# A change to a kernel

A Trainium2 kernel in raw Bass. Each change is traced through the code before it is run; then its result is given, and at the end why.

## The reference

~~~python
import numpy as np
import jax
import jax.numpy as jnp
def _softmax(x, axis=-1):
    return jax.nn.softmax(x, axis=axis)
def _gelu(x):
    return jax.nn.gelu(x, approximate=True)
def _silu(x):
    return jax.nn.silu(x)
def _sigmoid(x):
    return jax.nn.sigmoid(x)
def _layernorm(x, axis=-1, eps=1e-05):
    m = jnp.mean(x, axis=axis, keepdims=True)
    v = jnp.var(x, axis=axis, keepdims=True)
    return (x - m) / jnp.sqrt(v + eps)
def _scatter_add(tgt, idx, src, axis=0):
    return tgt.at[idx].add(src)
def _segment_sum(src, seg, n):
    return jax.ops.segment_sum(src, seg, n)
kernel_name = 'mk_recurrent_d1_jaxref_r4_da2846'
def setup_inputs(seed: int=0):
    np.random.seed(seed)
    _w = jnp.asarray
    def _L0_attn_setup():
        import jax, jax.numpy as jnp
        import numpy as np
        D_IN = 512
        D_OUT = 512
        NUM_HEADS = 16
        HEAD_DIM = D_OUT // NUM_HEADS
        BLOCK_SIZE = 512
        BATCH = 4
        key = jax.random.key(seed)
        k_x, k_q, k_k, k_v, k_o = jax.random.split(key, 5)
        scale = 1.0 / np.sqrt(D_IN)
        return {'x': jax.random.normal(k_x, (BATCH, BLOCK_SIZE, D_IN), dtype=jnp.float32), 'Wq': jax.random.normal(k_q, (D_OUT, D_IN), dtype=jnp.float32) * scale, 'Wk': jax.random.normal(k_k, (D_OUT, D_IN), dtype=jnp.float32) * scale, 'Wv': jax.random.normal(k_v, (D_OUT, D_IN), dtype=jnp.float32) * scale, 'Wo': jax.random.normal(k_o, (D_OUT, D_OUT), dtype=jnp.float32) * scale}
    _L0_attn_in = _L0_attn_setup()
    def _L0_ffn_setup():
        import jax, jax.numpy as jnp
        import numpy as np
        B, S, D, H = (4, 512, 512, 2048)
        def fwht(x):
            orig_shape = x.shape
            n = orig_shape[-1]
            x = x.reshape(-1, n)
            h = 1
            while h < n:
                xb = x.reshape(-1, n // (2 * h), 2, h)
                a = xb[:, :, 0, :]
                b = xb[:, :, 1, :]
                x = jnp.stack([a + b, a - b], axis=2).reshape(-1, n)
                h *= 2
            scale = jnp.asarray(1.0 / np.sqrt(n), dtype=x.dtype)
            return (x * scale).reshape(orig_shape)
        key = jax.random.key(seed)
        kx, k1, k2, k3 = jax.random.split(key, 4)
        x = jax.random.normal(kx, (B, S, D), dtype=jnp.float32)
        W1 = jax.random.normal(k1, (H, D), dtype=jnp.float32) * (1.0 / np.sqrt(D))
        W2 = jax.random.normal(k2, (D, H), dtype=jnp.float32) * (1.0 / np.sqrt(H))
        W3 = jax.random.normal(k3, (H, D), dtype=jnp.float32) * (1.0 / np.sqrt(D))
        return {'x': x, 'W1': W1, 'W2': W2, 'W3': W3}
    _L0_ffn_in = _L0_ffn_setup()
    _d = {'L0_attn_x': _L0_attn_in['x'], 'L0_attn_Wq': _L0_attn_in['Wq'], 'L0_attn_Wk': _L0_attn_in['Wk'], 'L0_attn_Wv': _L0_attn_in['Wv'], 'L0_attn_Wo': _L0_attn_in['Wo'], 'L0_ffn_W1': _L0_ffn_in['W1'], 'L0_ffn_W2': _L0_ffn_in['W2'], 'L0_ffn_W3': _L0_ffn_in['W3']}
    _x0 = _d['L0_attn_x']
    _d['L0_attn_x'] = jax.random.normal(jax.random.fold_in(jax.random.key(seed), 1), (2, 1024, 512), dtype=_x0.dtype)
    del _x0
    return _d
def reference(L0_attn_x, L0_attn_Wq, L0_attn_Wk, L0_attn_Wv, L0_attn_Wo, L0_ffn_W1, L0_ffn_W2, L0_ffn_W3):
    def _L0_attn_ref(x, Wq, Wk, Wv, Wo):
        import jax, jax.numpy as jnp
        import numpy as np
        D_IN = 512
        D_OUT = 512
        NUM_HEADS = 16
        HEAD_DIM = D_OUT // NUM_HEADS
        BLOCK_SIZE = 512
        BATCH = 4
        b, t, _ = x.shape
        def proj(W):
            return (x @ W.T).reshape(b, t, NUM_HEADS, HEAD_DIM).transpose(0, 2, 1, 3)
        q, k, v = (proj(Wq), proj(Wk), proj(Wv))
        scores = jnp.einsum('bhqd,bhkd->bhqk', q, k) / jnp.sqrt(jnp.float32(HEAD_DIM))
        causal = jnp.triu(jnp.ones((t, t), dtype=bool), k=1)
        scores = jnp.where(causal, -jnp.inf, scores)
        attn = jax.nn.softmax(scores, axis=-1)
        ctx = jnp.einsum('bhqk,bhkd->bhqd', attn, v)
        ctx = ctx.transpose(0, 2, 1, 3).reshape(b, t, D_OUT)
        return ctx @ Wo.T
    def _L0_ffn_ref(x, W1, W2, W3):
        import jax, jax.numpy as jnp
        import numpy as np
        B, S, D, H = (4, 512, 512, 2048)
        def fwht(x):
            orig_shape = x.shape
            n = orig_shape[-1]
            x = x.reshape(-1, n)
            h = 1
            while h < n:
                xb = x.reshape(-1, n // (2 * h), 2, h)
                a = xb[:, :, 0, :]
                b = xb[:, :, 1, :]
                x = jnp.stack([a + b, a - b], axis=2).reshape(-1, n)
                h *= 2
            scale = jnp.asarray(1.0 / np.sqrt(n), dtype=x.dtype)
            return (x * scale).reshape(orig_shape)
        up_gate = jnp.einsum('bsd,hd->bsh', x, W1)
        up_lin = jnp.einsum('bsd,hd->bsh', x, W3)
        hidden = jax.nn.silu(up_gate) * up_lin
        hidden = fwht(hidden)
        out = jnp.einsum('bsh,dh->bsd', hidden, W2)
        return out
    x = L0_attn_x
    xn = _layernorm(x, axis=-1)
    s = _L0_attn_ref(xn, L0_attn_Wq, L0_attn_Wk, L0_attn_Wv, L0_attn_Wo)
    g = _silu(_L0_ffn_ref(xn, L0_ffn_W1, L0_ffn_W2, L0_ffn_W3))
    x = x + s * g
    return x
_drawn_inputs = setup_inputs
def setup_inputs(seed=0):
    import zlib
    import numpy as np
    out = dict(_drawn_inputs(seed))
    spreads = {}
    factors = {}
    for name, (base, spread) in spreads.items():
        noise = np.random.default_rng([zlib.crc32(name.encode()), seed]).standard_normal(out[name].shape)
        drawn = base * np.exp(spread * noise) if base else spread * noise
        out[name] = jnp.asarray(drawn.astype(out[name].dtype))
    for name, factor in factors.items():
        out[name] = (out[name] * factor).astype(out[name].dtype)
    return out
~~~

## The kernel

This version passes the check below. Parts that the changes do not touch are left out, as marked.

~~~python
import concourse.bass as bass
from concourse import mybir
from contextlib import ExitStack
import itertools
F32 = mybir.dt.float32
F32R = mybir.dt.float32r
F16 = mybir.dt.float16
BF16 = mybir.dt.bfloat16
ALU = mybir.AluOpType
ACT = mybir.ActivationFunctionType
AX = mybir.AxisListType
P = 128
B, S, D = 2, 1024, 512
HID = 2048
NH, DH = 16, 32
KT = D // P
JT = HID // P
NT = S // P
W = 512
NC = S // W
TPC = W // P
SCALE = float(DH) ** -0.5
# ... lines 23 to 28 stand in the diff
W2_SQUARES = {10: ((0, 0), (0, 1)), 11: ((0, 2), (0, 3))}
W2_SQUARES_OF_V = {5: ((1, 0), (1, 1)), 6: ((1, 2), (1, 3))}
# ... lines 31 to 35 left out
STACK = 3 * DH
# ... lines 37 to 39 left out
NS = len(STEPS)
NP = NS // 2
MAX_ORDER = [7, 0, 5, 1, 6, 2, 4, 3]
NE = 2
SLOTS = NH * NS
DRAIN = 6
CT_AT = 0
FFN_PRE = 8
# ... lines 48 to 55 left out
CTX_AT = [7, 10, 15]
# ... lines 57 to 65 left out
NB = 4
GROUPS = 4
LAST_SLAB_AT = 4
GMM = 3 * KT
FFN_SHARE = [4, 5, 4, 3, 5, 3, 4, 4, 4, 3, 5, 4]
X_PARTS = [(0, 1), (1, 2), (2, 3), (3, 4), (4, 6), (6, 8)]
# ... lines 72 to 74 left out
SCAN_AFTER = {10: (1,), 13: (2, 3)}
SQUARES_AFTER = {8: (0,), 13: (1,)}
SQUARES_OF_V = {4: (2,), 5: (3,)}
SCAN_FIRST, SCAN_GROUP = 4, 2
SPLIT_WK_AFTER, ROOT_AFTER = 1, 2
BUSY_FIRST, BUSY_LAST = 42, 6
STATS_AT = [(0, 1), (1, 1)]
NORM_AT = [(1, 0), (2, 0)]
FFN_ALL = NH * GROUPS * GMM
def ffn_upto(g):
    even, last = SLOTS - NS, SLOTS + 2
    if g < even:
        return FFN_PRE + (g + 1) // NS * GROUPS * GMM + sum(FFN_SHARE[:(g + 1) % NS])
    done = FFN_PRE + even * GROUPS * GMM // NS
# ... lines 89 to 96 stand in the diff
    with ctx:
        def sb(name, shape, dt, stack=ctx):
            return stack.enter_context(nc.sbuf_tensor(name, shape, dt))
        def bank(name, banks=1):
            return ctx.enter_context(nc.psum_tensor(name, [P, banks, W], F32))
        def sem(name):
            return ctx.enter_context(nc.semaphore(name))
# ... lines 104 to 116 left out
        stats = sb("stats", [P, NT, 6], F32)
        mv = sb("mv", [P, NT, 2], F32)
# ... lines 119 to 124 stand in the diff
            hidden = sb("hidden", [P, JT, S], F32, r)
        w_hi = [sb(f"w{m}_hi", [P, KT, D], F32R) for m in range(2)]
        w_lo = [sb(f"w{m}_lo", [P, KT, D], F32R) for m in range(2)]
        wv_abs_r = sb("wv_abs_r", [P, KT, D], F32R)
        wv_hi = sb("wv_hi", [P, KT, D], F16)
        wv_lo = sb("wv_lo", [P, KT, D], F16)
        wht_in = [sb(f"wht_in{i}", [P, JT, P], F32) for i in range(2)]
# ... lines 132 to 138 stand in the diff
            widths = [min(W, (c + 1) * W - k * P) for c, k in STEPS]
            with ExitStack() as q:
                xt_hi = sb("xt_hi", [P, KT, S], F32R, q)
                xt_lo = sb("xt_lo", [P, KT, S], F32R, q)
            p_hi = [sb(f"p_hi{u}", [P, widths[2 * u] + widths[2 * u + 1]], F16, r) for u in range(NP)]
            p_lo = [sb(f"p_lo{u}", [P, widths[2 * u] + widths[2 * u + 1]], F16, r) for u in range(NP)]
            squares = sb("squares", [P, 2 * D], F16, r)
            expd = [sb(f"expd{i}", [P, 2 * W], F32, r) for i in range(NE)]
            sb("room_after_p", [P, 4 * KT * S - 2 * sum(widths) - 2 * D - 4 * NE * W], F16, r)
# ... lines 148 to 157 stand in the diff
            x16_hi = sb("x16_hi", [P, KT, S], F16, r)
# ... lines 159 to 166 stand in the diff
            scan = sb("scan", [P, 2, D], F32, r)
# ... lines 168 to 174 stand in the diff
        sb("room_after_g_hi0", [P, JT // 2, D], F16)
        g_lo = [sb("g_lo0", [P, JT // 2, D], F16)]
        sb("room_after_g_lo0", [P, JT // 2, D], F16)
        ct_hi = [sb(f"ct_hi{i}", [P, KT, P], F32R) for i in range(2)]
        ct_lo = [sb(f"ct_lo{i}", [P, KT, P], F32R) for i in range(2)]
# ... lines 180 to 186 stand in the diff
        h_lo = [sb(f"h_lo{i}", [P, JT // 2, P], F16) for i in range(2)]
        x_in = [sb(f"x_in{i}", [P, D], F32) for i in range(2)]
        y = [sb(f"y{i}", [P, D], F32) for i in range(2)]
        F = [bank("f0"), bank("f1")]
        S_PAIR = bank("s", 2)
        SB = [S_PAIR[:, i:i + 1, :] for i in range(2)]
        M = bank("m", 2)
        X = bank("xs")
        O = bank("o")
        const_ready = sem("const_ready")
        had_in = sem("had_in")
        phase_done = sem("phase_done")
        x_loaded = [sem(f"x_loaded{i}") for i in range(len(X_PARTS))]
        weight_in = [sem(f"weight_in{i}") for i in range(5)]
        w2_in = [sem(f"w2_in{i}") for i in range(5)]
        split_hi, split_lo = sem("split_hi"), sem("split_lo")
        stats_done, mv_done, var_done, sqrt_done, newton = (
            sem(n) for n in ("stats_done", "mv_done", "var_done", "sqrt_done", "newton"))
# ... lines 205 to 210 stand in the diff
        wo_in, wo_hi_done, wo_lo_done = sem("wo_in"), sem("wo_hi_done"), sem("wo_lo_done")
        qk_stored = [sem(f"qk_stored{i}") for i in range(NB)]
        wht_loaded = [sem(f"wht_loaded{i}") for i in range(2)]
        wht_step, wht_stored = sem("wht_step"), sem("wht_stored")
        ones_ready, ssq_ready = sem("ones_ready"), sem("ssq_ready")
        stack_in = [sem(f"stack_in{i}") for i in range(3)]
        max_ps, max_done, mt_ps, m_hi_done, m_lo_done, m_in = (
            sem(n) for n in ("max_ps", "max_done", "mt_ps", "m_hi_done", "m_lo_done", "m_in"))
        scores_ps, exp_done, mask_done, p_hi_done, p_lo_done, pv_done = (
            sem(n) for n in ("scores_ps", "exp_done", "mask_done", "p_hi_done", "p_lo_done", "pv_done"))
        max_begun, mask_begun = sem("max_begun"), sem("mask_begun")
        o_copied, rden_done, sum_done, ctx_done = (
            sem(n) for n in ("o_copied", "rden_done", "sum_done", "ctx_done"))
# ... lines 224 to 228 left out
        ct_ps, ct_hi_done, ct_lo_done, attn_ps, attn_done = (
            sem(n) for n in ("ct_ps", "ct_hi_done", "ct_lo_done", "attn_ps", "attn_done"))
        w2_sum, w2_sum_ps, g_scale_step = sem("w2_sum"), sem("w2_sum_ps"), sem("g_scale_step")
        had_ready, w2_hi_done, w2_lo_done = sem("had_ready"), sem("w2_hi_done"), sem("w2_lo_done")
        had_ps, g_hi_done, g_lo_done, g_stored = (
            sem(n) for n in ("had_ps", "g_hi_done", "g_lo_done", "g_stored"))
        g_in = [sem(f"g_in{i}") for i in range(2)]
        h_hi_done = [sem(f"h_hi_done{i}") for i in range(2)]
        h_lo_done = [sem(f"h_lo_done{i}") for i in range(2)]
        h_used = [sem(f"h_used{i}") for i in range(2)]
        silu_t, silu_s = sem("silu_t"), sem("silu_s")
        silu_a = [sem(f"silu_a{i}") for i in range(2)]
        x_again = [sem(f"x_again{i}") for i in range(2)]
# ... lines 242 to 248 stand in the diff
        def weights_loaded(b, i):
            return (b * len(range(i % 5, NQ, 5)) + i // 5 + 1) * 16
# ... lines 251 to 253 left out
        def after(e, s, count):
            if count > 0:
                e.wait_ge(s, count)
# ... lines 257 to 260 left out
        QK_GROUPS = ([(c, m, o) for c in range(NC - 1) for m in range(2) for o in range(KT)]
# ... lines 262 to 266 left out
        def group_bank(g):
            return (F[0], O if g < NQK else SB[0], X if g < NQK else O, F[1])[g % 4][:, 0, :]
# ... lines 269 to 286 left out
        def x16_no(b, t):
            return b * NT + X16_ORDER.index(t) + 1
        def score_cols(c, k):
            need, end = max(c * W, k * P), (c + 1) * W
            return min(need, end - 2 * P), need, end
        def max_parts(t):
            half = (t + 1) * P // 2
            if t >= TPC:
                return M[:].rearrange("p b w -> p (b w)")[:, W - half:W + half], [(0, half), (half, 2 * half)]
            return X[:, 0, 0:(t + 1) * P], [(0, (t + 1) * P)]
        def masked_by_matmul(n, t):
            return 0 < n < NH and t not in MASK_ON_DVE
        def ct_bank(t):
# ... lines 300 to 305 stand in the diff
        def stacks_loaded(n):
            b, j = divmod(n, NH)
# ... lines 308 to 315 stand in the diff
        def masks_upto(n, u):
            return n * (NT // 2) + sum(masked_pair(i) for i in range(u + 1))
        def pair_widths(u):
            return widths[2 * u + 1], widths[2 * u]
# ... lines 320 to 322 left out
        def pair_bank(u):
            w1, w0 = pair_widths(u)
            return S_PAIR[:].rearrange("p b w -> p (b w)")[:, W - w1:W + w0]
# ... lines 326 to 335 left out
        for q in range(0, SLOTS, TPC):
            at = min(q // NS * NS + CTX_AT[q % NS // TPC], SLOTS + 2)
# ... lines 338 to 346 left out
        def _(sp):
            begin_at_one(sp, *y_stored)
# ... lines 349 to 354 stand in the diff
                xv = x[b].rearrange("(t p) d -> p t d", p=P)
                def load_part(i):
                    at = slice(*X_PARTS[i])
                    sp.dma_start(xb[:, at, :], xv[:, at, :]).then_inc(x_loaded[i], 16)
# ... lines 359 to 378 left out
            def project(b):
# ... lines 380 to 385 left out
                    load_slab(1)
# ... lines 387 to 394 stand in the diff
                    if b == 0:
# ... lines 396 to 399 left out
                    if g == FIRST_STACK:
                        for i in range(NB):
                            sp.wait_ge(qk_stored[i], (b * (NQK // NB) + (FIRST_HEAD_GROUP - i) // NB + 1) * QK_STORES)
# ... lines 403 to 407 left out
                for i in range(NB):
                    sp.wait_ge(qk_stored[i], (b + 1) * (NQK // NB) * QK_STORES)
                load_w13(b * NH + 1)
                store_maxima(b * NH)
            def scan_w13(t):
                if t > SCAN_FIRST:
# ... lines 414 to 419 stand in the diff
            def load_w13(n):
                after(sp, w13_lo_done, 4 * n)
# ... lines 422 to 433 stand in the diff
                    n = n0 + j
                    if j + 2 < NH:
                        after(sp, scores_ps, n * NP)
# ... lines 437 to 462 left out
            def tail(b):
                if b == 0:
                    for a in range(0, JT, 2):
# ... lines 466 to 469 left out
                        half, at = divmod(a, JT // 2)
# ... lines 471 to 512 left out
        def _(pool):
# ... lines 514 to 524 left out
            def slab_step(s, st, half, part):
# ... lines 526 to 547 left out
                if n > 1:
                    at = (slice(None), slice(part * n // 2, (part + 1) * n // 2))
                    o, a, c = dv[at][:, :, half, :], sv[at][:, :, 0, :], sv[at][:, :, 1, :]
                else:
                    at = slice(part * h * P // 2, (part + 1) * h * P // 2)
# ... lines 553 to 565 left out
            def w13_low(n, piece):
                pool.wait_ge(w13_hi_done, 2 * n + piece // 2 + 1)
                at = (slice(None), piece // 2, slice(piece % 2 * (D // 2), (piece % 2 + 1) * (D // 2)))
# ... lines 569 to 585 left out
            def heads(b):
                for j in range(NH):
# ... lines 588 to 601 left out
                    for part in range(2):
                        if n < LAST_SLAB_AT - 1:
                            late_steps(1)
                        of = j - LAST_SLAB_AT
# ... lines 606 to 608 left out
            for b in range(B):
                if b > 0:
                    pool.wait_ge(h_used[1], 1 + b * NT)
                pool.memset(vparts[:, :, :, 2 * DH:VN], 1.0).then_inc(ones_ready, 1)
                if b == 0:
# ... lines 614 to 619 stand in the diff
                for piece in range(4):
                    w13_low(b * NH, piece)
# ... lines 622 to 625 left out
        @block.scalar
        def _(act):
# ... lines 628 to 633 stand in the diff
            def root(b, half):
                c = slice(half * TPC, (half + 1) * TPC)
                act.wait_ge(var_done, 2 * b + half + 1)
                act.activation(std[:, c], var[:, c], ACT.Sqrt).then_inc(sqrt_done, 1)
            def xt(b, t):
# ... lines 639 to 641 left out
                act.activation(xt_hi[:, :, t * P:(t + 1) * P], xt_bank(t).rearrange("p (k c) -> p k c", k=KT),
                               ACT.Copy).then_inc(xt_hi_done, 1)
            def x16(b, t):
                act.wait_ge(xt_lo_done, b * NT + t + 1)
                act.activation(x16_hi[:, :, t * P:(t + 1) * P], xt_bank(t).rearrange("p (k c) -> p k c", k=KT),
                               ACT.Copy, scale=X_TOP).then_inc(x16_hi_done, 1)
            def project(b):
                def qk(g):
# ... lines 650 to 657 stand in the diff
                        split_weight(b, i)
# ... lines 659 to 669 stand in the diff
                        xt(b, t)
                    if g - 1 in WV_AT:
# ... lines 672 to 700 left out
            def scale_w13(n, m):
# ... lines 702 to 704 left out
                act.activation(w13[:, m, :], w13[:, m, :], ACT.Copy, scale=w13_scale[:, n % NH:n % NH + 1]
                               ).then_inc(w13_scaled, 1)
            def exp(q):
                u = q % NP
                act.wait_ge(scores_ps, q + 1)
                after(act, p_lo_done, q - NE + 1)
                act.activation(expd[q % NE][:, 0:sum(pair_widths(u))], pair_bank(u), ACT.Exp).then_inc(exp_done, 1)
            def probs_hi(q):
                n, u = divmod(q, NP)
                act.wait_ge(exp_done, q + 1)
                if masked_pair(u):
                    act.wait_ge(mask_done, masks_upto(n, u))
                after(act, pv_done, (n - 1) * NS + 2 * u + 2)
                act.activation(p_hi[u][:], expd[q % NE][:, 0:sum(pair_widths(u))], ACT.Copy
                               ).then_inc(p_hi_done, 1)
            def copy_o(n, c):
                act.wait_ge(pv_done, n * NS + (NS if c else TPC))
# ... lines 722 to 732 left out
            def w13_squares(n):
# ... lines 734 to 738 left out
                act.activation(scan_tile(n) if n else w13_hi[0][:], scan_tile(n), ACT.Square,
                               accum_out=w13_ssq[:, n:n + 1]).then_inc(w13_sum, 1)
            def w2_squares(slab, piece):
# ... lines 742 to 752 left out
                if slab < 2:
                    act.activation(SB[1][:, 0, :], v[:, piece * W:(piece + 1) * W], ACT.Square,
                                   accum_out=w2_ssq[:, column:column + 1]).then_inc(w2_sum, 1)
                else:
                    act.activation(squares[:], v[:, piece * 2 * D:(piece + 1) * 2 * D], ACT.Square,
                                   scale=1.0 if slab == 2 else 4.0,
                                   accum_out=w2_ssq[:, column:column + 1]).then_inc(w2_sum, 1)
            def w13_high(n, m):
                after(act, ffn_ps, (n - 1) * GROUPS)
                act.wait_ge(w13_scaled, 2 * n + m + 1)
                act.activation(w13_hi[n % 2][:, m, :], w13[:, m, :], ACT.Copy).then_inc(w13_hi_done, 1)
            def maxima_hi(n):
                act.wait_ge(mt_ps, n + 1)
                if n - 1 in SUM_PLAN:
                    act.wait_ge(w13_sum_ps, SUM_PLAN[n - 1] + 1)
# ... lines 768 to 774 stand in the diff
                act.wait_ge(split_lo, split_no(b, NQ))
                for i in range(NB):
                    act.wait_ge(qk_stored[i], (b + 1) * (NQK // NB) * QK_STORES)
# ... lines 778 to 809 left out
            def tail(b):
# ... lines 811 to 828 left out
                for t in range(NT):
                    if t >= 1:
                        attn_copy(t - 1)
                    if t < NT:
# ... lines 833 to 836 left out
                        if b == 0:
                            for a in (2 * t, 2 * t + 1):
                                act.wait_ge(had_ps, a + 1)
                                act.activation(g_hi[a // (JT // 2)][:, a % (JT // 2), :], had_bank(a), ACT.Copy,
                                               scale=g_scale[:, a:a + 1]).then_inc(g_hi_done, 1)
# ... lines 842 to 871 left out
        def _(dve):
            begin_at_one(dve, *silu_a)
            def split_weight(b, i):
                dve.wait_ge(split_hi, split_no(b, i) + 1)
                hi, lo = w_hi[i // KT], w_lo[i // KT]
# ... lines 877 to 897 left out
            def scale_wv(b, kt):
                dve.wait_ge(v_scale_step, 2)
                dve.wait_ge(wv_in, (b + 1) * 16)
                dve.tensor_tensor(wv_raw[:, kt, :], wv_raw[:, kt, :], v_scale[:], ALU.mult).then_inc(wv_scaled, 1)
            def split_wv(b, kt):
# ... lines 903 to 910 stand in the diff
                    dve.bn_stats(stats[:, t, :], xb[:, t, :]).then_inc(stats_done, 1)
            def normalise(b, half):
                tiles, c = range(half * TPC, (half + 1) * TPC), slice(half * TPC, (half + 1) * TPC)
# ... lines 914 to 917 left out
                dve.wait_ge(mv_done, (n + 1) * TPC)
                dve.tensor_scalar(var[:, c], mv[:, c, 1], EPS, None, ALU.add).then_inc(var_done, 1)
# ... lines 920 to 931 left out
            def xt(b, t):
                dve.wait_ge(xt_hi_done, b * NT + t + 1)
                at = (slice(None), slice(None), slice(t * P, (t + 1) * P))
                dve.tensor_tensor(xt_lo[at], xt_bank(t).rearrange("p (k c) -> p k c", k=KT),
                                  xt_hi[at].bitcast(F32), ALU.subtract).then_inc(xt_lo_done, 1)
            def x16(b, t):
                dve.wait_ge(x16_hi_done, x16_no(b, t))
                at = (slice(None), slice(None), slice(t * P, (t + 1) * P))
                dve.scalar_tensor_tensor(x16_lo[at], xt_bank(t).rearrange("p (k c) -> p k c", k=KT), X_TOP,
                                         x16_hi[at], ALU.mult, ALU.subtract).then_inc(x16_lo_done, 1)
            def scale_of_w13(n):
                at = (slice(None), tiles_of(n))
                power, scale = (v[at].bitcast(mybir.dt.int32) for v in (w13_pow, w13_scale))
# ... lines 945 to 957 left out
            def scale_of_g():
                power, scale = (v[:].bitcast(mybir.dt.int32) for v in (w2_power, w2_scale))
# ... lines 960 to 979 left out
                dve.tensor_scalar(g_scale[:], w13_unscale[:], h_top_back[:, 0:1], w2_scale[:, 0:1], ALU.mult, ALU.mult
                                  ).then_inc(g_scale_step, 1)
# ... lines 982 to 989 stand in the diff
                    normalise(b, 0)
                    for t in range(TPC):
# ... lines 992 to 998 stand in the diff
                        for i in range(KT, 2 * KT):
# ... lines 1000 to 1005 stand in the diff
                        x16(b, t)
# ... lines 1007 to 1021 left out
                for t in range(NT):
# ... lines 1023 to 1026 left out
                    dve.wait_ge(proj_hi_done, b * NG + g + 1)
                    dve.scalar_tensor_tensor(vparts[:, t, :, 0:DH], heads_of(group_bank(g)), V_BACK,
                                             vparts[:, t, :, DH:2 * DH], ALU.mult, ALU.subtract
                                             ).then_inc(proj_lo_done, 1)
# ... lines 1031 to 1037 stand in the diff
                        if b == 0:
                            scale_of_w13(1)
                for r in range(FIRST_MAX_AT.count(None)):
                    maxima(b * NH + 1, r)
            def maxima(n, r):
# ... lines 1043 to 1046 left out
                bank, _ = max_parts(t)
                if masked_by_matmul(n, t):
                    dve.tensor_reduce(mx[n % 2][:, t:t + 1], bank, axis=AX.X, op=ALU.max).then_inc(max_done, 1)
                    return
                dve.tensor_tensor_reduce(out=bank, in0=bank,
                                         in1=causal[:, S - width:S], scale=1.0, scalar=LOWEST, op0=ALU.add,
# ... lines 1053 to 1059 stand in the diff
                dve.wait_ge(p_hi_done, q + 1)
                dve.tensor_tensor(p_lo[u][:], expd[q % NE][:, 0:sum(pair_widths(u))], p_hi[u][:], ALU.subtract
# ... lines 1062 to 1184 left out
        def _(pe):
# ... lines 1186 to 1201 left out
            def project(b):
                def first_groups():
# ... lines 1204 to 1216 left out
                    pe.wait_ge(xt_hi_done, b * NT + TPC)
                    products(0, 0)
                    pe.wait_ge(xt_lo_done, b * NT + TPC)
# ... lines 1220 to 1225 stand in the diff
                    if g >= 4:
# ... lines 1227 to 1232 stand in the diff
                        pe.wait_ge(xt_lo_done, b * NT + (c + 1) * TPC)
# ... lines 1234 to 1253 left out
                for g in range(2, NG):
                    if g - NQK in MAX_BEFORE:
                        pe.wait_ge(proj_lo_done, b * NG + NQK)
# ... lines 1257 to 1259 left out
                    if g - NQK == MT_BEFORE:
                        transpose_maxima(b * NH)
# ... lines 1262 to 1267 stand in the diff
                        bound_of_v()
                    if b == 0 and g == 3 * KT:
                        transpose_v_scale()
                    if b == 0 and g == NQK:
                        pe.wait_ge(proj_lo_done, NQK - 1)
                        sum_of_squares(0)
                for r in range(FIRST_MAX_AT.count(None)):
# ... lines 1275 to 1280 stand in the diff
                pe.wait_ge(x16_lo_done, x16_no(0, 6))
# ... lines 1282 to 1299 left out
            def maxima(n, r):
# ... lines 1301 to 1309 left out
                if r == 1 and n - 2 in SUM_PLAN:
# ... lines 1311 to 1317 stand in the diff
                if masked_by_matmul(n, t):
                    mm = pe.matmul(bank[:, t * P:(t + 1) * P], ident_b[:], causal[:, S - P:S], start=False, stop=True,
                                   skip_group_check=True)
                mm.then_inc(max_ps, 1)
            def transpose_maxima(n):
                pe.wait_ge(max_done, (n + 1) * NT)
                pe.transpose(X[0:NT, 0, 0:P], mx[n % 2][:], ident[:]).then_inc(mt_ps, 1)
            def scores(q):
                n, u = divmod(q, NP)
                if u == 0:
                    pe.wait_ge(m_in, (n + 1) * 32)
                after(pe, exp_done, q)
                for s in (2 * u + 1, 2 * u):
                    c, k = STEPS[s]
                    start, _, end = score_cols(c, k)
                    bank = SB[0][:, 0, W - (end - start):W] if s % 2 else SB[1][:, 0, 0:end - start]
# ... lines 1334 to 1336 left out
            def context(q):
                n, s = divmod(q, NS)
                c, k = STEPS[s]
                _, need, end = score_cols(c, k)
# ... lines 1341 to 1346 left out
                for t in range(need // P, end // P):
                    at = t * P - need
# ... lines 1349 to 1371 left out
            def heads(b):
# ... lines 1373 to 1375 left out
                def some_ffn(at, upto):
                    while at < upto:
                        j, i = divmod(at, GROUPS * GMM)
                        end = min(GROUPS * GMM, i + upto - at)
# ... lines 1380 to 1509 left out
~~~

## The check

Each version is built for the chip and then run in the instruction-level simulator with its race detector on. The run must end, and the outputs must be finite and agree with the reference within bounds. A version can fail by a data race, a semaphore race, a deadlock, NaN or inf, wrong values, a read of memory that it has not written, or a refusal by the build. The simulator fills memory that was never written with NaN and refuses most reads of bytes that still belong to an earlier tile. The race detector takes semaphore waits and drains, with what follows from them, as order. Queue order serves between TensorE's matmuls and transposes, except in the row-tile case below; on another engine it does not order a compute instruction's write after an earlier compute instruction's read, whatever the distance. It also counts as data races, when nothing orders them, two engines on one PSUM bank and 32-partition quadrant, reads included; two matmuls from different row tiles of one tiling mode into one bank and quadrant; and two Pool instructions in which different Q7 cores both read or both write the same 16 partitions, the cores being counted from each operand's start partition. A wait on an engine's compute instruction covers its earlier compute instructions. Most reads of SBUF or PSUM bytes last written under another tensor's name are refused, padding included.

## Change 1, to the kernel above

~~~diff
--- before.py
+++ after.py
@@ -23,6 +23,7 @@
 EPS = 1e-5
 ONES_AFTER = [3, 4, 5]
 X_TOP = 2048.0
+M_TOP = 4096.0
 H_BACK = 2.0 ** -45
 G_TOP = 8.0 * 2.0 ** -51 * float(HID) ** -0.5
 W2_SUMS = 12
@@ -89,8 +90,9 @@
     return min(FFN_ALL, done + (FFN_ALL - done) * (g + 1 - even) // (last + 1 - even))
 def ffn_slot(i):
     return next(g for g in range(-1, SLOTS + DRAIN) if ffn_upto(g) > i)
+NQ = 2 * KT
 def build(nc, x, wq, wk, wv, wo, w1w3, w2, hadamard, out):
-    qk_parts = nc.dram_tensor("qk_parts", [4, D, S], F32R, kind="Internal").ap()
+    qk_parts = nc.dram_tensor("qk_parts", [4, D, S], F16, kind="Internal").ap()
     w2b_dram = nc.dram_tensor("w2_butterflied", [JT, P, D], F32, kind="Internal").ap()
     g_dram = nc.dram_tensor("w2_transformed", [2, P, JT, D], F16, kind="Internal").ap()
     ctx = ExitStack()
@@ -119,6 +121,8 @@
         var, std, rstd, tmp = (sb(n, [P, NT], F32) for n in ("var", "std", "rstd", "tmp"))
         w13_scale, w13_half, w13_unscale = (sb(n, [P, JT], F32) for n in ("w13_scale", "w13_half", "w13_unscale"))
         g_scale = sb("g_scale", [P, JT], F32)
+        qk_power, qk_scale, qk_back, qk_ssq = (sb(n, [P, w], F32) for n, w in (
+            ("qk_power", 2), ("qk_scale", 2), ("qk_back", 1), ("qk_ssq", NQ)))
         w2_power, w2_scale, h_top, h_top_back, g_back = (
             sb(n, [P, 1], F32) for n in ("w2_power", "w2_scale", "h_top", "h_top_back", "g_back"))
         with ExitStack() as r:
@@ -132,7 +136,7 @@
         with ExitStack() as r:
             xb = sb("xb", [P, NT, D], F32, r)
         with ExitStack() as r:
-            qk_st = [sb(f"qk_st{i}", [P, 2, S], F32R, r) for i in (1, 2)]
+            qk_st = [sb(f"qk_st{i}", [P, 2, 2 * S], F16, r) for i in (1, 2)]
         wo_hi = sb("wo_hi", [P, KT, D], F32R)
         wo_lo = sb("wo_lo", [P, KT, D], F32R)
         with ExitStack() as r:
@@ -148,10 +152,10 @@
             w13_hi0 = sb("w13_hi0", [P, 2, D], F16, r)
             w13_lo0 = sb("w13_lo0", [P, 2, D], F16, r)
             mx = [sb(f"mx{i}", [P, NT], F32, r) for i in range(2)]
-            m_hi = sb("m_hi", [NT, P], F32R, r)
-            m_lo = sb("m_lo", [NT, P], F32R, r)
+            m_hi = sb("m_hi", [NT, 2 * P], F16, r)[:, 0:P]
+            m_lo = sb("m_lo", [NT, 2 * P], F16, r)[:, 0:P]
             ones_r = sb("ones_r", [P, P], F32R, r)
-            qk_lo3 = sb("qk_lo3", [P, W], F32R, r)
+            qk_lo3 = sb("qk_lo3", [P, 2 * W], F16, r)
             w13_ssq, w13_pow = (sb(n, [P, JT], F32, r) for n in ("w13_ssq", "w13_pow"))
             w2_ssq = sb("w2_ssq", [P, JT], F32, r)
             sb("room_before_x", [P, 2 * D - 2 * NT - 3 * P - W - 3 * JT], F32, r)
@@ -159,8 +163,8 @@
             x16_lo = sb("x16_lo", [P, KT, S], F16, r)
             vparts = sb("vparts", [P, NT, NH, VC], F16, r)
             with ExitStack() as q:
-                qk_hi = [sb(f"qk_hi{i}", [P, W], F32R, q) for i in range(NB)]
-                qk_lo = [*(sb(f"qk_lo{i}", [P, W], F32R, q) for i in range(NB - 1)), qk_lo3]
+                qk_hi = [sb(f"qk_hi{i}", [P, 2 * W], F16, q)[:, 0:W] for i in range(NB)]
+                qk_lo = [t[:, 0:W] for t in (*(sb(f"qk_lo{i}", [P, 2 * W], F16, q) for i in range(NB - 1)), qk_lo3)]
                 had = sb("had", [P, P], F32, q)
             w13_hi = [w13_hi0, sb("w13_hi1", [P, 2, D], F16, r)]
             w13_lo = [w13_lo0, sb("w13_lo1", [P, 2, D], F16, r)]
@@ -168,7 +172,9 @@
             sb("room_before_o", [P, W + 5 * P], F32, r)
             o_sb = [sb(f"o_sb{i}", [P, TPC, VN], F32, r) for i in range(NC)]
             rden = [sb(f"rden{i}", [P, TPC], F32, r) for i in range(NC)]
-            qk_st.insert(0, sb("qk_st0", [P, 2, S], F32R, r))
+            qk_st.insert(0, sb("qk_st0", [P, 2, S], F16, r))
+            qk_squares = sb("qk_squares", [P, D], F32, r)
+        qk_st = [t[:, :, 0:S] for t in qk_st]
         q_st = [t[:, 0, :] for t in qk_st]
         k_st = [t[:, 1, :] for t in qk_st]
         g_hi = [sb("g_hi0", [P, JT // 2, D], F16)]
@@ -180,7 +186,7 @@
         g_hi.append(sb("g_hi1", [P, JT // 2, D], F16))
         sb("room_after_g_hi1", [P, JT // 2, D], F16)
         g_lo.append(sb("g_lo1", [P, JT // 2, D], F16))
-        sb("room_after_g_lo1", [P, JT // 2 * D - P], F16)
+        sb("room_after_g_lo1", [P, JT // 2 * D - 2 * P], F16)
         h_hi = [sb(f"h_hi{i}", [P, JT // 2, P], F16) for i in range(2)]
         w2_hi = [sb(f"w2_hi{i}", [P, D], F32R)[:] for i in range(2)]
         w2_lo = [sb(f"w2_lo{i}", [P, D], F32R)[:] for i in range(2)]
@@ -205,6 +211,7 @@
         xn_done, xt_ps, xt_hi_done, xt_lo_done = (
             sem(n) for n in ("xn_done", "xt_ps", "xt_hi_done", "xt_lo_done"))
         proj_ps, proj_hi_done, proj_lo_done = (sem(n) for n in ("proj_ps", "proj_hi_done", "proj_lo_done"))
+        wqk_sum, wqk_sum_ps, qk_scale_step = sem("wqk_sum"), sem("wqk_sum_ps"), sem("qk_scale_step")
         wv_in, wv_abs, bound_ps, v_scale_step, unscale_ps, unscale_done = (
             sem(n) for n in ("wv_in", "wv_abs", "bound_ps", "v_scale_step", "unscale_ps", "unscale_done"))
         wv_scaled, wv_hi_done, wv_lo_done = sem("wv_scaled"), sem("wv_hi_done"), sem("wv_lo_done")
@@ -242,7 +249,6 @@
         y_done = [sem(f"y_done{i}") for i in range(2)]
         y_stored = [sem(f"y_stored{i}") for i in range(2)]
         block = ctx.enter_context(nc.Block())
-        NQ = 2 * KT
         def split_no(b, i):
             return b * NQ + i
         raw = [*stage, w13[:, 0, :], w13[:, 1, :]]
@@ -300,6 +306,10 @@
             return (X[:, 0, :], M[:, 1, :])[t] if t < 2 else SB[t % 2][:, 0, :]
         def had_bank(a):
             return (X, O)[a % 2][:, 0, :]
+        def wqk_sum_bank(m):
+            return (F[1], X)[m][:, 0, 0:KT]
+        def qk_scale_steps(m):
+            return (4, 9)[m]
         def diagonal(s):
             c, k = STEPS[s]
             return k - c * TPC if k >= c * TPC else None
@@ -308,8 +318,8 @@
             return (b * len(range(j % 3, NH, 3)) + j // 3 + 1) * STACK_LOADS
         def load_stack(sp, n):
             for part, of in enumerate((slice(0, 3, 2), slice(0, 4, 3), slice(1, 3))):
-                sp.dma_start(qk_st[n % NH % 3][part * DH:(part + 1) * DH].bitcast(F32),
-                             qk_parts[of, n % NH * DH:(n % NH + 1) * DH, :].rearrange("w d s -> d w s").bitcast(F32)
+                sp.dma_start(qk_st[n % NH % 3][part * DH:(part + 1) * DH],
+                             qk_parts[of, n % NH * DH:(n % NH + 1) * DH, :].rearrange("w d s -> d w s")
                              ).then_inc(stack_in[n % NH % 3], 16)
         def masked_pair(u):
             return diagonal(2 * u) is not None
@@ -349,6 +359,8 @@
             def load_weight(b, i):
                 if i >= 5:
                     sp.wait_ge(split_lo, split_no(b, i) - 4)
+                    if b == 0:
+                        sp.wait_ge(wqk_sum, i - 4)
                 sp.dma_start(raw[i % 5], (wq, wk)[i // KT][i % KT * P:(i % KT + 1) * P, :]
                              ).then_inc(weight_in[i % 5], 16)
             def load_first(b):
@@ -387,8 +399,7 @@
                 for g, (c, m, o) in enumerate(QK_GROUPS):
                     sp.wait_ge(proj_lo_done, b * NG + g + 1)
                     for part, src in enumerate((qk_hi, qk_lo)):
-                        sp.dma_start(qk_parts[2 * m + part, o * P:(o + 1) * P, c * W:(c + 1) * W].bitcast(F32),
-                                     src[g % NB][:].bitcast(F32)).then_inc(qk_stored[g % NB], 16)
+                        sp.dma_start(qk_parts[2 * m + part, o * P:(o + 1) * P, c * W:(c + 1) * W], src[g % NB][:]).then_inc(qk_stored[g % NB], 16)
                     if b == 0 and g in SLABS:
                         step, slab = SLABS[g]
                         step(slab)
@@ -414,6 +425,7 @@
                     sp.wait_ge(w13_sum, t)
                 elif t == 1:
                     sp.wait_ge(split_lo, NQ)
+                    sp.wait_ge(wqk_sum, NQ)
                 elif t == 2:
                     sp.wait_ge(wv_lo_done, KT)
                 sp.dma_start(scan_tile(t), w1w3[t]).then_inc(scan_in[t % 3], 16)
@@ -422,12 +434,13 @@
                 after(sp, wo_lo_done, n // NH * KT)
                 if n % NH == 0:
                     sp.wait_ge(split_lo, split_no(n // NH, 5))
+                    sp.wait_ge(wqk_sum, 5)
                 sp.dma_start(w13[:], w1w3[n % NH]).then_inc(w13_in, 16)
             def store_maxima(n):
                 sp.wait_ge(m_lo_done, n + 1)
                 for row, part in ((STACK, m_hi), (STACK + 1, m_lo)):
-                    sp.dma_start(q_st[n % NH % 3][row:row + 1, :].rearrange("o (t p) -> o t p", p=P).bitcast(F32),
-                                 part[:].bitcast(F32)).then_inc(m_in, 16)
+                    sp.dma_start(q_st[n % NH % 3][row:row + 1, :].rearrange("o (t p) -> o t p", p=P), part[:]
+                                 ).then_inc(m_in, 16)
             def heads(b):
                 n0 = b * NH
                 for j in range(NH):
@@ -614,6 +627,7 @@
                     pool.memset(ones_r[:].bitcast(F32), 1.0).then_inc(ones_ready, 1)
                     pool.memset(w13_ssq[:], 0.0).then_inc(ssq_ready, 1)
                     pool.memset(w2_ssq[:], 0.0).then_inc(ssq_ready, 1)
+                    pool.memset(qk_ssq[:], 0.0).then_inc(ssq_ready, 1)
                     pool.wait_ge(xn_done, NT)
                     transform_slab(0)
                     transform_slab(1)
@@ -628,6 +642,11 @@
             def split_weight(b, i):
                 act.wait_ge(weight_in[i % 5], weights_loaded(b, i))
                 act.activation(w_hi[i // KT][:, i % KT, :], raw[i % 5], ACT.Copy).then_inc(split_hi, 1)
+            def wqk_squares(i):
+                act.wait_ge(ssq_ready, 3)
+                if i:
+                    act.wait_ge(wqk_sum, i)
+                act.activation(qk_squares[:], raw[i % 5], ACT.Square, accum_out=qk_ssq[:, i:i + 1]).then_inc(wqk_sum, 1)
             def split_wv(b, kt):
                 act.wait_ge(wv_scaled, b * KT + kt + 1)
                 act.activation(wv_hi[:, kt, :], wv_raw[:, kt, :], ACT.Copy, scale=WV_TOP).then_inc(wv_hi_done, 1)
@@ -650,8 +669,10 @@
                     act.wait_ge(proj_ps, b * NG + g + 1)
                     if b > 0 or g >= NB:
                         act.wait_ge(qk_stored[g % NB], (b * NQK + g) // NB * QK_STORES)
-                    act.activation(qk_hi[g % NB][:], group_bank(g), ACT.Copy,
-                                   scale=SCALE if QK_GROUPS[g][1] == 0 else 1.0).then_inc(proj_hi_done, 1)
+                    m = QK_GROUPS[g][1]
+                    act.wait_ge(qk_scale_step, qk_scale_steps(m))
+                    act.activation(qk_hi[g % NB][:], group_bank(g), ACT.Copy, scale=qk_scale[:, m:m + 1]
+                                   ).then_inc(proj_hi_done, 1)
                 if b == 0:
                     root(b, 0)
                     for i in range(KT - 1):
@@ -659,11 +680,15 @@
                     for t in range(TPC):
                         xt(b, t)
                     split_weight(b, KT - 1)
+                    for i in range(KT):
+                        wqk_squares(i)
                 for g in range(NQK):
                     qk(g)
                     if g == SPLIT_WK_AFTER:
                         for i in range(KT, 2 * KT):
                             split_weight(b, i)
+                            if b == 0:
+                                wqk_squares(i)
                     if b == 0 and g == ROOT_AFTER:
                         root(b, 1)
                     for t in XT_AFTER.get(g, ()):
@@ -768,7 +793,7 @@
                 if n - 1 == W2_SUM_AT:
                     act.wait_ge(w2_sum_ps, 1)
                 after(act, m_in, n * 32)
-                act.activation(m_hi[:], X[0:NT, 0, 0:P], ACT.Copy, scale=-1.0).then_inc(m_hi_done, 1)
+                act.activation(m_hi[:], X[0:NT, 0, 0:P], ACT.Copy, scale=-1.0 / M_TOP).then_inc(m_hi_done, 1)
             def heads(b):
                 n0 = b * NH
                 act.preload_act_table(ACT.Exp)
@@ -903,8 +928,25 @@
                 dve.wait_ge(wv_hi_done, b * KT + kt + 1)
                 dve.scalar_tensor_tensor(wv_lo[:, kt, :], wv_raw[:, kt, :], WV_TOP, wv_hi[:, kt, :],
                                          ALU.mult, ALU.subtract).then_inc(wv_lo_done, 1)
-            def statistics(b, half):
-                for t in range(half * TPC, (half + 1) * TPC):
+            def scale_of_qk(m):
+                at, done = slice(m, m + 1), 4 * m
+                power, scale = (v[:, at].bitcast(mybir.dt.int32) for v in (qk_power, qk_scale))
+                dve.wait_ge(wqk_sum_ps, m + 1)
+                dve.tensor_reduce(qk_power[:, at], wqk_sum_bank(m), axis=AX.X, op=ALU.add).then_inc(qk_scale_step, 1)
+                dve.wait_ge(qk_scale_step, done + 1)
+                dve.tensor_scalar(power, power, 1, 0x7F800000, ALU.logical_shift_right, ALU.bitwise_and
+                                  ).then_inc(qk_scale_step, 1)
+                dve.wait_ge(qk_scale_step, done + 2)
+                dve.tensor_scalar(scale, power, 0x7F800000, 0, ALU.bitwise_xor, ALU.bitwise_or
+                                  ).then_inc(qk_scale_step, 1)
+                dve.wait_ge(qk_scale_step, done + 3)
+                dve.tensor_scalar(qk_scale[:, at], qk_scale[:, at], 2.0 ** -57, 2.0 ** 60, ALU.mult, ALU.min
+                                  ).then_inc(qk_scale_step, 1)
+                if m:
+                    dve.scalar_tensor_tensor(qk_back[:], qk_power[:, 0:1], SCALE * 2.0 ** 112, qk_power[:, 1:2],
+                                             ALU.mult, ALU.mult).then_inc(qk_scale_step, 1)
+            def statistics(b, half, skip=0, count=TPC):
+                for t in range(half * TPC + skip, half * TPC + skip + count):
                     for i, (first, _) in enumerate(X_PARTS):
                         if first == t:
                             dve.wait_ge(x_loaded[i], (b + 1) * 16)
@@ -982,8 +1024,9 @@
             def project(b):
                 def qk(g):
                     dve.wait_ge(proj_hi_done, b * NG + g + 1)
-                    ps, hi = group_bank(g), qk_hi[g % NB][:].bitcast(F32)
-                    dve.scalar_tensor_tensor(qk_lo[g % NB][:], ps, SCALE if QK_GROUPS[g][1] == 0 else 1.0, hi,
+                    m = QK_GROUPS[g][1]
+                    dve.wait_ge(qk_scale_step, qk_scale_steps(m))
+                    dve.scalar_tensor_tensor(qk_lo[g % NB][:], group_bank(g), qk_scale[:, m:m + 1], qk_hi[g % NB][:],
                                              ALU.mult, ALU.subtract).then_inc(proj_lo_done, 1)
                 if b == 0:
                     statistics(b, 0)
@@ -992,7 +1035,9 @@
                         xt(b, t)
                     for i in range(KT):
                         split_weight(b, i)
-                    statistics(b, 1)
+                    statistics(b, 1, 0, 2)
+                    scale_of_qk(0)
+                    statistics(b, 1, 2, 2)
                 for g in range(NQK):
                     qk(g)
                     if g == SPLIT_WK_AFTER:
@@ -1000,6 +1045,8 @@
                             split_weight(b, i)
                     if b == 0 and g == ROOT_AFTER:
                         normalise(b, 1)
+                    if b == 0 and g == KT - 1:
+                        scale_of_qk(1)
                     for t in XT_AFTER.get(g, ()):
                         xt(b, t)
                     for t in X16_AFTER.get(g, ()):
@@ -1031,7 +1078,7 @@
                     if b == 0 and t == 0:
                         scale_of_w13(0)
                     if t in ONES_AFTER:
-                        dve.memset(k_st[ONES_AFTER.index(t)][STACK:STACK + 2, :].bitcast(F32), 1.0
+                        dve.memset(k_st[ONES_AFTER.index(t)][STACK:STACK + 2, :], M_TOP
                                    ).then_inc(ones_ready, 1)
                     if t == MT_BEFORE - 1:
                         maxima_lo(b * NH)
@@ -1053,7 +1100,7 @@
                                          op1=ALU.max, accum_out=mx[n % 2][:, t:t + 1]).then_inc(max_done, 1)
             def maxima_lo(n):
                 dve.wait_ge(m_hi_done, n + 1)
-                dve.scalar_tensor_tensor(m_lo[:], X[0:NT, 0, 0:P], -1.0, m_hi[:].bitcast(F32), ALU.mult,
+                dve.scalar_tensor_tensor(m_lo[:], X[0:NT, 0, 0:P], -1.0 / M_TOP, m_hi[:], ALU.mult,
                                          ALU.subtract).then_inc(m_lo_done, 1)
             def probs_lo(q):
                 u = q % NP
@@ -1220,6 +1267,8 @@
                     products(0, 1)
                     products(1, 0)
                     products(1, 1)
+                    if b == 0:
+                        sum_of_wqk(0)
                     products(0, 2).then_inc(proj_ps, 1)
                     products(1, 2).then_inc(proj_ps, 1)
                 def group(g):
@@ -1227,6 +1276,10 @@
                         pe.wait_ge(proj_lo_done, b * NG + g - 3)
                     elif b > 0 and g == 3:
                         pe.wait_ge(silu_a[1], 1 + b * (NT // 2))
+                    if b == 0 and g == 3:
+                        pe.wait_ge(qk_scale_step, 1)
+                    if b == 0 and g == 6:
+                        pe.wait_ge(qk_scale_step, 5)
                     o = group_bank(g)
                     if g < NQK:
                         c, m, r = QK_GROUPS[g]
@@ -1262,6 +1315,8 @@
                         if b == 0:
                             sum_of_squares(1)
                     group(g)
+                    if b == 0 and g == KT - 1:
+                        sum_of_wqk(1)
                     for t in XT_AFTER.get(g, ()):
                         transpose_xn(b, t)
                     if b == 0 and g == BOUND_AFTER:
@@ -1275,6 +1330,12 @@
                     maxima(b * NH + 1, r)
                 pe.wait_ge(proj_lo_done, (b + 1) * NG - 3)
                 ffn(b * NH, 0, FFN_PRE)
+            def sum_of_wqk(m):
+                pe.wait_ge(ones_ready, 2)
+                after(pe, proj_lo_done, 3 * m)
+                pe.wait_ge(wqk_sum, (m + 1) * KT)
+                pe.matmul(wqk_sum_bank(m), ones_r[:].bitcast(F32), qk_ssq[:, m * KT:(m + 1) * KT], start=True, stop=True
+                          ).then_inc(wqk_sum_ps, 1)
             def bound_of_v():
                 pe.wait_ge(ones_ready, 2)
                 pe.wait_ge(xt_lo_done, NT)
@@ -1311,7 +1372,7 @@
                     pe.wait_ge(w13_scale_step, 5 * SUM_PLAN[n - 2] + 1)
                 if r == 1 and n - 2 == W2_SUM_AT:
                     pe.wait_ge(g_scale_step, 1)
-                bank, parts = max_parts(t) if t else (X[:, 0, 0:2 * P], [(0, 2 * P)])
+                bank, parts = max_parts(t)
                 for at, end in parts:
                     mm = pe.matmul(bank[:, at:end], q[0:STACK, t * P:(t + 1) * P], k[0:STACK, at:end],
                                    start=True, stop=True)
~~~

### Trace

1. The hunks, in the diff's order.
- `M_TOP`, a global `NQ`, and `qk_parts` F32R to F16.
- New `qk_power`, `qk_scale`, `qk_back`, `qk_ssq`.
- `qk_st1/2`, `m_hi/m_lo`, `qk_lo3`, `qk_hi/qk_lo` become F16 views of equal byte size. `qk_st0` halves and `qk_squares` is added. `room_after_g_lo1` shrinks by 256 B.
- Semaphores `wqk_sum`, `wqk_sum_ps`, `qk_scale_step`; helpers `wqk_sum_bank` (F[1], X) and `qk_scale_steps` (4, 9).
- SP: stack loads, stores and maxima stores lose bitcasts. `load_weight`, `scan_w13`, `load_w13` gain waits on `wqk_sum`.
- Pool: memset of `qk_ssq`.
- ACT: `wqk_squares`; `qk` scales by `qk_scale`; `maxima_hi` scales by -1/M_TOP.
- DVE: `scale_of_qk`; `qk` and `maxima_lo` follow; the ones rows become M_TOP; `statistics` is split.
- PE: `sum_of_wqk`, new waits in `group`, `max_parts(t)` for t = 0.

2. Space. The four new tensors hold 8, 8, 4 and 32 bytes per partition. `qk_st0` goes from 8192 to 4096 B and `qk_squares` adds 2048, so that scope shrinks. The room loses 256 B, which shifts `h_hi`, `w2_hi` and later names down slightly. No growth beyond the freed bytes is visible.

3. Does `load_weight` overwrite a slot before its squares are read? For i = 5, slot 0 held weight 0. The waits are `split_lo >= 1` and `wqk_sum >= 1`. For i = 7, slot 2 held weight 2 and the wait is `wqk_sum >= 3`. `load_w13(0)` overwrites slots 3 and 4, last read by squares 3 and 4, and `sp.wait_ge(wqk_sum, 5)` covers both. `scan_w13(1)` waits for all eight. Closed.

4. `wqk_squares`: `act.wait_ge(ssq_ready, 3)` follows three Pool memsets, including `qk_ssq`, which precede `pool.wait_ge(xn_done, NT)`. Square i waits for `wqk_sum >= i` before rewriting `qk_squares`, so the write-after-write is ordered. The accumulator goes to SBUF in fp32, which is legal.

5. Can the sums deadlock? For m = 0, PE needs `wqk_sum >= 4`. ACT makes it after `xt` 0..3 and `split_weight` 3, before `qk(0)`. DVE runs two statistics tiles, then `scale_of_qk(0)`, which waits for `wqk_sum_ps >= 1`. PE issues that ahead of `products(0, 2)`, so nothing in it needs `qk(0)`. For m = 1, PE runs the sum after group 3 with `proj_lo_done >= 3` and `wqk_sum >= 8`. ACT makes squares 4..7 after `qk(1)`. DVE reaches `scale_of_qk(1)` after `qk(3)`, whose group precedes the sum on PE. `qk(4)` needs step 9 and comes later on both engines. No cycle on the printed lines.

6. Banks. The sum for m = 0 is in F[1]; group 3 is the next writer there and waits for `qk_scale_step >= 1`, the reduce that reads it. The sum for m = 1 is in X; group 2 used X and `proj_lo_done >= 3` covers its readers. Group 6 returns to X and waits for step 5, the second reduce. Steps count 1..4 for m = 0 and 5..8 plus 9 for `qk_back`. Only DVE increments this semaphore, in order. Both banks close.

7. The arithmetic of the scale. Wq has 512*512 entries of variance 1/512, so the sum of squares is near 512. At 512 the exponent field is 136; shift and mask give 68, so `qk_power` = 2^-59. The xor gives 187, that is 2^60, and times 2^-57 gives `qk_scale` = 8 (16 just below 512). Bound: a normalised row has norm about 22.6 and the Frobenius norm is about 22.6, so |q|*8 is at most about 4096, inside fp16. `qk_back` = 2^-59 * SCALE * 2^112 * 2^-59 = SCALE/64, exactly the factor that undoes both scales and applies 1/sqrt(32).

8. Who reads `qk_back`? It is written in `scale_of_qk(1)`. The old `SCALE if QK_GROUPS[g][1] == 0 else 1.0` is gone from both ACT and DVE `qk`. The stacks are then loaded unchanged, and `scores` multiplies them. The exponential is printed in full and untouched by any hunk: `act.activation(expd[q % NE][:, 0:sum(pair_widths(u))], pair_bank(u), ACT.Exp)`. It has no `scale=`. Unseen lines are unaltered and cannot name a tensor that this diff introduces. No added line reads `qk_back`. The Trainium skill's ScalarE page gives ACTIVATE as func(scale * in + bias), so here Exp receives the unscaled difference.

9. Size of the error. The PSUM score is 64 * q·k minus the row maximum in the same units, where the passing kernel had 0.177 * q·k. The ratio is 64/0.177, about 362. q·k has a spread near 5.7, so the exponent argument now has a spread of about 360. Unmasked columns are at or below the causal maximum, so their exp stays at most about 1, and the softmax becomes almost an argmax.

10. What of masked columns? The maxima are taken over causal keys: `in1=causal[...]` with `op0=ALU.add`, or the identity matmul onto the last P columns. The score bank gets no mask before Exp: `probs_hi` waits for `mask_done` after `exp_done`, so masking follows the exponential. In row 0 the maximum is the score of key 0 alone, and the diagonal tile also holds keys 1..127. Many of these exceed it by hundreds; fp32 exp overflows above about 88. The ScalarE page says special values and saturation go through the tables, and a high Exp is +inf. So `expd` holds inf in the first diagonal pair. The mask instruction is in left-out lines, so whether it selects zero or multiplies cannot be read; a multiplication would give NaN.

11. Remaining places. The M_TOP rows: ones become 4096 (exact in fp16) and the maxima are divided by 4096, so the product restores -max; a maximum of a few thousand becomes about 1, with hi + lo precise. The t = 0 bank narrows to 128 columns, matching `max_parts(0)`, which is what the reducer reads. `maxima_lo` reads one PSUM input and one SBUF input. Stores of F16 views have equal dtypes on both sides, so no cast on the SP queue.

12. Weighing. Synchronisation and space close on printed lines. The certain fault is the unread `qk_back`: Exp is fed values about 362 times too large. Its first effect is overflow to inf in the masked part of a diagonal tile, on every schedule; if the mask removed every inf and nothing checked on the way, the outputs would still be wrong. The forecast is inf on the way, with finite wrong values as the runner-up.

Verdict before the run: it produces NaN or inf (chance of passing: 3 in 100).

### Result

The version produced NaN or inf.

~~~text
NonfiniteError: dt.float32@s_set+128:[[1024, 128], [1, 896]]_acted has 551 nonfinite elements, 0.4804338727678571%
~~~

## Trying a fix

Steps 8 to 10 found it. The message's `s` tile from column 128, 896 wide, is a `pair_bank` of widths 384 and 512 under Exp; 551 of 128 * 896 elements is its 0.4804 percent. Exp must apply `qk_back`; no other printed reader of the pair needs it.

~~~diff
--- before.py
+++ after.py
@@ -734,5 +734,6 @@
                 act.wait_ge(scores_ps, q + 1)
                 after(act, p_lo_done, q - NE + 1)
-                act.activation(expd[q % NE][:, 0:sum(pair_widths(u))], pair_bank(u), ACT.Exp).then_inc(exp_done, 1)
+                act.activation(expd[q % NE][:, 0:sum(pair_widths(u))], pair_bank(u), ACT.Exp,
+                               scale=qk_back[:, 0:1]).then_inc(exp_done, 1)
             def probs_hi(q):
                 n, u = divmod(q, NP)
~~~

Scores and the subtracted maxima carry the same power of two, so one factor at Exp restores the passing kernel's argument, masked columns included. `qk_back` is complete at step 9, for which ScalarE already waited in `qk(4)`, so no new wait is needed. No space or semaphore count changes. The remaining risk is a fault hidden behind the overflow, such as the narrower tiles' aliasing or a race in left-out lines. Chance of passing: 88 in 100.

The patched version passed the check.

The pass confirms that `scale=qk_back[:, 0:1]` cures the fault: Exp again receives the score difference in the reference's units, the fp16 change stays whole, and no wait or overlap is given up. The forecast's risks, aliasing of the narrower tiles and a race in left-out lines, did not show in the check; the patched version was not run on a chip.

## Why change 1 failed

The deciding rule is that a scaled operand's inverse must be applied by the time a nonlinear function through which the factor does not pass, such as Exp, takes the value: the Trainium skill's ScalarE page gives ACTIVATE as func(scale * in + bias), and the rest is the code's arithmetic. Before the change, `qk` itself applied `SCALE` to q, so Exp needed none. A chip would be harmed too: causal scores also reach Exp at least about 362 times too large, so the softmax is wrong even without an inf (not run).

The trace in hindsight. The forecast was right. Step 8 decided it, and steps 7, 9 and 10 turned the missing read into an overflow; the numbers of step 7 recount. Steps 9 and 12 are too definite with the factors 64 and 362. They hold only where both sums of squares reach 512. The expected sum is 512 with a spread of about 1.4, and each sum below 512 doubles its scale by step 7, so the ratio is about 362, 724 or 1448. `qk_back` follows the scales in every case. That the large finite inputs of step 10 gave nonfinite values is shown by the run. That the nonfinite elements were future keys is likely, since the message does not name them. The result makes step 10's doubt about the left-out mask moot, because the nonfinite values were reported on the activation itself.

Steps 5 and 6 rest partly on left-out lines, among them the one that defines `xt_bank`. The patched version keeps the second sum in bank X after group 3 and passed, so the check found neither a deadlock nor a race there.

To carry over. When a change moves operands into scaled units, follow the inverse factor to the instruction that must read it. Where Exp runs before the causal mask, check masked scores against fp32 overflow too.
